# A change to a kernel

A Trainium2 kernel in raw Bass for eight cores. Each change is traced through the code before it is run; then its result is given, and at the end why.

## The inputs

From the reference program:

~~~python
kernel_name = 'mk_seq_postln_d1_jaxref_1024_7f197d'
~~~

The reference program's inputs, by name, type and shape, before any split over the cores:

~~~text
L0_attn_x: float32 [8, 2048, 1024]
L0_attn_W_qkv: float32 [3072, 1024]
L0_attn_b_qkv: float32 [3072]
L0_attn_W_gate: float32 [1024, 1024]
L0_attn_b_gate: float32 [1024]
L0_ffn_wqkv: float32 [2, 1024, 1536]
L0_ffn_q_scale: float32 [2, 64]
L0_ffn_k_scale: float32 [2, 64]
L0_ffn_wo: float32 [2, 512, 1024]
L0_ffn_ln_g: float32 [2, 1024]
L0_ffn_ln_b: float32 [2, 1024]
L0_ffn_w1: float32 [2, 1024, 5460]
L0_ffn_b1: float32 [2, 5460]
L0_ffn_w2: float32 [2, 2730, 1024]
L0_ffn_b2: float32 [2, 1024]
~~~

## The kernel

This version passes the check below. Parts that the changes do not touch are left out, as marked.

~~~python
import numpy as np
import ml_dtypes
from contextlib import ExitStack
import concourse.bass as bass
import concourse.mybir as mybir
from concourse.alu_op_type import AluOpType as OP
from concourse.bass_utils import run_bass_kernel_spmd
F32 = mybir.dt.float32
BF16 = mybir.dt.bfloat16
FP16 = mybir.dt.float16
AX = mybir.AxisListType
AF = mybir.ActivationFunctionType
BB = ml_dtypes.bfloat16
T, D, DJ = 2048, 1024, 8
NB, BT = 4, 512
XW = 16 + BT
HEADS, DH, INNER = 8, 64, 512
WIN = 512
HID = 2730
NPC = 22
TAIL = HID - 21 * 128
QK_SCALE = 8.0
NSTEP = 8
NSLOT = 5
NLOAD = 19
C_K, C_V, C_G, C_Q = 0, 8, 16, 24
C_L, C_LW = 32, 70
O_B1A, O_B1G, O_B2, O_LG, O_LB, O_KS, O_QS = 0, 22, 44, 52, 60, 68, 69
N_VEC = C_L + 2 * C_LW
SEM_NAMES = (
# ... lines 31 to 33 left out
    "k_sb", "kv", "cum", "carry", "t1", "g_lin", "g_exp", "g_ln", "gate", "gated", "s_sum",
    "l_sq", "l_m2", "l_var", "l_ln", "l_rs", "l_mr", "l_mul", "l_ap", "h_mul", "h_ap", "hn", "halo",
    "x1_st0", "x1_st1", "x1_st2", "x1_st3",
    "z_sq", "ss_ln", "rn", "zn", "rot_a", "rot_b", "roped", "v_sb",
# ... lines 38 to 41 left out
def weave(main, side, lo=0.0, hi=1.0):
    out, n, k = [], len(main), 0
    for i, p in enumerate(main):
        out.append(p)
        f = ((i + 1) / n - lo) / (hi - lo)
        upto = len(side) if i == n - 1 else max(0, min(len(side), int(round(f * len(side)))))
        out += side[k:upto]
        k = max(k, upto)
    return out
def a0_pieces(b, m0=0, m1=DJ, split=False):
    return [(k, b, m, x) for m in range(m0, m1) for x in "GKVQ"
            for k in (("a0h", "a0") if split else ("a0",))]
def ln_stats(kind, i):
    out = [("lq", kind, i, 0)]
    for j in range(DJ):
        if j + 1 < DJ:
            out.append(("lq", kind, i, j + 1))
        out.append(("lst", kind, i, j))
    return out + [("lch", kind, i)]
# ... lines 61 to 78 left out
    def spread(u, share):
        nonlocal k
        at = u + share if u < 16 else 16 + 1.6 * share if u == 16 else 17.6 + 0.4 * share
        upto = int(len(fill) * at / 18 + 1e-6)
        out.extend(fill[k:upto])
        k = max(k, upto)
# ... lines 85 to 106 left out
def w1_pieces(n):
    return [("w1", n, c, x) for c in range(NPC - 1) for x in "ga"] + [("w1", n, NPC - 1, "t")]
def w2_pieces(n):
    return [("w2", n, dc, pc) for dc in range(DJ) for pc in range(NPC)]
# ... lines 111 to 164 left out
class Prog:
    def __init__(self, nc):
        self.nc = nc
        self.st = ExitStack()
        self.order = build_order()
        self._number()
        self._declare_dram()
        self._alloc()
        self.S = {n: self.st.enter_context(nc.semaphore(n)) for n in SEM_NAMES}
    def _number(self):
        self.F, self.RB, self.SQ = {}, {}, {}
        self.LQ, self.LAP, self.HC, self.NAP = {}, {}, {}, {}
        self.AI = {}
        filled = sq = lq = ap = halo = hap = 0
        self.HAP = {}
        attn = False
        banks, opened = [0, 1, 2], set()
        for p in self.order:
# ... lines 183 to 205 left out
            if k in ("lq", "qk"):
                self.SQ[p] = sq % 4
                sq += 1
            if k == "lch":
                self.LQ[p[1:]] = lq
                self.LAP[p[1:]] = ap
                self.HAP[p[1:]] = hap
# ... lines 213 to 228 left out
        for p in self.order:
            if p[0] in ("lq", "lst"):
                self.LQ[p[1:3]] = self.LQ[p[1], p[2]]
    def _declare_dram(self):
        nc = self.nc
        def inp(name, shape, dt=F32):
            return nc.dram_tensor(name, shape, dt, kind="ExternalInput").ap()
# ... lines 236 to 248 left out
        self.dout = nc.dram_tensor("outT", [D, T], F32, kind="ExternalOutput").ap()
        self.dx1 = nc.dram_tensor("x1h", [NB, 128, DJ * BT], BF16, kind="Internal").ap()
    def sb(self, name, cols, dtype=BF16):
        return self.st.enter_context(self.nc.sbuf_tensor(name, [128, cols], dtype))
    def _alloc(self):
# ... lines 254 to 261 left out
        self.TAB = self.sb("TAB", 4 * BT, FP16)
        self.SQB = self.sb("SQB", 4 * BT)
        self.RN = self.sb("RN", 2 * BT, F32)
        self.ZN = self.sb("ZN", 2 * BT, FP16)
        self.RA = self.sb("RA", 2 * BT, FP16)
        self.RBT = self.sb("RBT", BT, FP16)
        self.P = self.sb("P", 2 * 1280)
        self.PT = self.sb("PT", 2 * 1280)
        self.MASK = self.sb("MASK", 256)
        self.NM = self.sb("NM", 4, F32)
        self.DEN = self.sb("DEN", 4, F32)
        self.RC = self.sb("RC", 2, F32)
        self.V1 = self.sb("V1", BT, F32)
        self.R = self.sb("R", BT, F32)
        self.MR = self.sb("MR", BT, F32)
        self.RH, self.MRH = (self.R[:].bitcast(BF16)[:, BT * k:BT * (k + 1)] for k in range(2))
        self.TMP = self.sb("TMP", 2 * BT, F32)
        self.SB = self.sb("SB", DJ * BT)
        self.OB = self.SB[:].bitcast(F32)
        self.HN = self.sb("HN", DJ * BT)
        self.GT = self.sb("GT", 2 * BT)
        self.X1 = self.sb("X1", DJ * BT)
        f = self.X1[:].bitcast(F32)
        self.KV, self.CS, self.E = f[:, 0:512], f[:, 512:1024], f[:, 1024:1536]
        self.T1, self.T2 = self.X1[:, 3072:3584], self.X1[:, 3584:4096]
        self.KB, self.GS = self.GT[:, 0:512], self.GT[:, 512:1024]
        self.VEC = self.sb("VEC", N_VEC, F32)
        self.GB = self.sb("GB", 8, F32)
        self.QS = self.sb("QS", 2, F32)
        self.CAR = self.sb("CAR", 8, F32)
        self.CST = self.sb("CST", 4, F32)
        self.ONEM = self.sb("ONEM", 128)
        self.BD = self.sb("BD", 128)
        self.EYE = self.sb("EYE", 128)
        self.SW = self.sb("SW", 128, FP16)
        ps = self.st.enter_context(self.nc.psum_tensor("pR", [128, 3 * 512], F32))
        self.pS = self.st.enter_context(self.nc.psum_tensor("pS", [128, 2048], F32))
        self.pO = self.st.enter_context(self.nc.psum_tensor("pO", [128, 512], F32))
        self.ring = [ps[:, 512 * k:512 * (k + 1)] for k in range(3)]
        self.pT = ps[:, 1024:1536].bitcast(BF16)
        self.XTv = self.XT[:].rearrange("p (j b n) -> p j b n", j=DJ, b=NB)
    def x(self, j, b, shift=0):
        o = (j * NB + b) * XW + 16 - shift
        return self.XT[:, o:o + BT]
    def xs(self, j, b):
        return self.x(j, b, 1 if j >= 4 else 0)
    def xj(self, j0, j1, b, shift=0):
        return self.XTv[:, j0:j1, b, 16 - shift:XW - shift]
    def zbuf(self, t, c):
        return t[:, BT * (c % 2):BT * (c % 2 + 1)]
    def slot(self, i):
        return self.WA[:, 4096 * (i % NSLOT):4096 * (i % NSLOT + 1)]
    def hg(self, c):
        o = 4096 * NSLOT + 512 * c
        return self.WA[:, o:o + 512]
    def sbank(self, k):
        return self.pS[:, 512 * k:512 * (k + 1)]
    def vec(self, l, o):
        c = C_L + C_LW * l + o
        return self.VEC[:, c:c + 1]
    def kt(self, g, slot, lo, hi):
        o = (g * 2 + slot) * BT
        return self.KT[:, o + lo:o + hi]
    def asum(self, b):
        return self.HN if b == 1 else self.SB
    def lsrc(self, kind, i, j):
        if kind == "A":
            return self.asum(i)[:, BT * j:BT * (j + 1)]
        if kind == "F":
            return self.xs(j, i % NB)
        return self.x(j, i)
    @staticmethod
    def window(n, t):
        return (4 - t if n % NB else 0), t + 1
    def pe(self, e):
        S, F = self.S, self.F
        free = [None, None, None]
        halved = None
        n_sc = n_zn = n_ss = n_ro = n_ln = n_ot = 0
        for p in self.order:
            k = p[0]
# ... lines 343 to 346 left out
                bank = self.ring[r]
            if k in ("a0", "a0h"):
                _, b, m, x = p
                i = self.AI[b, m]
                r = self.RB[p[1:]]
                bank = self.ring[r]
                rest = k == "a0" and halved == p[1:]
                if not rest:
                    if free[r]:
                        e.wait_ge(S[free[r][0]], free[r][1])
                    if m == 0 and x == "G":
                        e.wait_ge(S[f"x_in{b}"], 16)
                    if b == 0 and x == "G":
                        e.wait_ge(S[f"wa_in{m}"], 16)
                    if b == 0 and m == 0 and x in "KQ":
                        e.wait_ge(S["wa_kv0" if x == "K" else "wa_q0"], 16)
                w0 = 4096 * m + 1024 * "KVGQ".index(x)
                for j in range(4 if rest else 0, 4 if k == "a0h" else DJ):
                    if b == 0 and m == 0 and x == "G" and j == 4:
                        e.wait_ge(S["x_in0b"], 16)
                    ins = e.matmul(bank, self.WA[:, w0 + 128 * j:w0 + 128 * (j + 1)], self.x(j, b),
                                   start=(j == 0), stop=(j == DJ - 1))
                if k == "a0h":
                    halved = p[1:]
                else:
                    ins.then_inc(S["filled"], 1)
                    free[r] = ({"K": "k_sb", "V": "kv", "G": "g_lin", "Q": "t1"}[x], i + 1)
            elif k == "lst":
                _, kind, i, j = p
                q = self.LQ[kind, i]
                if j == 0:
                    e.wait_ge(S["const_in"], 80)
                    if n_sc:
                        e.wait_ge(S["p_exp"], 2 * n_sc)
                    if n_zn:
                        e.wait_ge(S["zn"], n_zn)
                        e.wait_ge(S["ss_ln"], n_ss)
                    if q:
                        e.wait_ge(S["l_mr"], q)
                e.wait_ge(S["l_sq"], 8 * q + j + 1)
                sq = self.SQ["lq", kind, i, j]
                e.matmul(self.sbank(2), self.ONEM[:], self.lsrc(kind, i, j),
                         start=(j == 0), stop=(j == DJ - 1))
                e.matmul(self.sbank(3), self.ONEM[:], self.SQB[:, BT * sq:BT * (sq + 1)],
                         start=(j == 0), stop=(j == DJ - 1)).then_inc(S["filled"], 1)
                n_ln = q + 1
            elif k == "qk":
                _, n, c = p
                l, b = n // NB, n % NB
                if c == 0:
                    if l == 0:
                        e.wait_ge(S["l_ap"], self.NAP["lap", b, 3])
                        e.wait_ge(S["wqkv_in"], 48)
                        e.wait_ge(S["prep"], 6)
                        if b:
                            e.wait_ge(S["halo"], self.HC["x1", b])
                    else:
                        e.wait_ge(S["x3"], 8 * (b + 1))
                        e.wait_ge(S["wqkv_in"], 96)
                        if b:
                            e.wait_ge(S["halo"], self.HC["x3", b])
                    if n_sc:
                        e.wait_ge(S["p_exp"], 2 * n_sc)
                if c == 2 and n_ln:
                    e.wait_ge(S["l_mr"], n_ln)
                if c >= 3:
                    e.wait_ge(S["zn"], 8 * n + c - 2)
                elif n:
                    e.wait_ge(S["zn"], 8 * n)
                for j in range(DJ):
                    o = 1024 * c + 128 * j
                    ins = e.matmul(self.sbank(c % 3), self.WQKV[:, o:o + 128], self.xs(j, b),
                                   start=(j == 0), stop=(j == DJ - 1))
                ins.then_inc(S["filled"], 1)
            elif k == "ss":
                _, n, c = p
                e.wait_ge(S["z_sq"], 8 * n + c + 1)
                if c == 0:
                    if n_ln:
                        e.wait_ge(S["l_mr"], n_ln)
                if n_ss:
                    e.wait_ge(S["ss_ln"], n_ss)
                q = self.SQ["qk", n, c]
                e.matmul(self.sbank(3), self.BD[:], self.SQB[:, BT * q:BT * (q + 1)],
                         start=True, stop=True).then_inc(S["filled"], 1)
                n_ss += 1
            elif k == "ro":
                n_ro += 1
            elif k == "zs":
                _, n, c = p
                e.wait_ge(S["zn"], 8 * n + c + 1)
                if n_ro:
                    e.wait_ge(S["rot_b"], n_ro)
                if c == 0 and n_ot:
                    e.wait_ge(S["o_sb"], n_ot)
                e.matmul(self.pO[:], self.SW[:], self.zbuf(self.ZN, c),
                         start=True, stop=True).then_inc(S["filled"], 1)
                n_zn += 1
            elif k == "v":
                _, n, t = p
                b = n % NB
                for j in range(DJ):
                    ins = e.matmul(bank, self.xs(j, b)[:, 128 * t:128 * (t + 1)],
                                   self.WQKV[:, 8192 + 512 * j:8192 + 512 * (j + 1)],
                                   start=(j == 0), stop=(j == DJ - 1))
                ins.then_inc(S["filled"], 1)
                free[r] = ("v_sb", 4 * n + t + 1)
            elif k == "sc":
                _, n, u = p
                g, t = u // 4, u % 4
                before, own = self.window(n, t)
                last = before + own - 1
                cuts = sorted({0, before, last, last + 1} | ({1} if before else set())
                              | ({4} if last >= 4 else set()))
                parts = [(1 - n % 2, 128 * (t + a), 128 * (t + z), 128 * a) if a < before else
                         (n % 2, 128 * (a - before), 128 * (z - before), 128 * a)
                         for a, z in zip(cuts, cuts[1:])]
                edges = [(0, 0)] if before else []
                edges.append((128, 128 * last))
                for hd in range(2):
                    if u == 0:
                        e.wait_ge(S["zn"], 8 * n + 8)
                        if hd:
                            e.wait_ge(S["ss_ln"], 8 * n + 8)
                    if hd and n_ln:
                        e.wait_ge(S["l_mr"], n_ln)
                    if n_sc:
                        e.wait_ge(S["p_exp"], 2 * n_sc - 1 + hd)
                    for m0, o in edges:
                        e.matmul(self.pS[:, 1024 * hd + o:1024 * hd + o + 128], self.EYE[:],
                                 self.MASK[:, m0:m0 + 128], start=True, stop=False)
                if t == 0:
                    e.wait_ge(S["roped"], 8 * n + 2 * g + 2)
                for i, (kslot, lo, hi, o) in enumerate(parts):
                    ends = i == len(parts) - 1 or parts[i + 1][3] // 512 > o // 512
                    for hd in range(2):
                        h = slice(64 * hd, 64 * hd + 64)
                        ins = e.matmul(self.pS[:, 1024 * hd + o:1024 * hd + o + hi - lo],
                                       self.QT[h, BT * g + 128 * t:BT * g + 128 * (t + 1)],
                                       self.kt(g, kslot, lo, hi)[h, :], start=False, stop=ends)
                ins.then_inc(S["filled"], 1)
                n_sc += 1
            elif k == "tp":
                _, n, u, hd = p
                U = 16 * n + u
                w = 128 * sum(self.window(n, u % 4))
                e.wait_ge(S["p_norm"], 2 * U + hd + 1)
                for c in range(w // 128):
                    o = 1280 * (U % 2) + w * hd + 128 * c
                    ins = e.transpose(self.pT[:, 128 * c:128 * (c + 1)], self.P[:, o:o + 128],
                                      self.EYE[:])
                ins.then_inc(S["filled"], 1)
                free[2] = ("pt_b" if hd else "pt_a", U + 1)
            elif k == "av":
                _, n, u = p
                g, t = u // 4, u % 4
                U = 16 * n + u
                if u < 4:
                    e.wait_ge(S["v_sb"], 4 * n + t + 1)
                if t == 0:
                    if n_ot:
                        e.wait_ge(S["o_sb"], n_ot)
                    e.wait_ge(S["rot_b"], n_ro)
                e.wait_ge(S["pt_a"], U + 1)
# ... lines 511 to 566 left out
    def act(self, e):
        S, F = self.S, self.F
# ... lines 569 to 571 left out
        for p in self.order:
# ... lines 573 to 580 left out
            elif k == "a0" and p[3] == "G":
                i = self.AI[p[1], p[2]]
                e.wait_ge(S["filled"], F[p])
                if i:
                    e.wait_ge(S["gate"], i)
                e.activation(self.E, self.ring[self.RB[p[1:]]], AF.Relu,
                             bias=self.GB[:, p[2]:p[2] + 1]).then_inc(S["g_lin"], 1)
                e.wait_ge(S["g_lin"], i + 1)
                e.activation(self.E, self.E, AF.Exp, bias=self.CST[:, 0:1],
                             scale=-1.0).then_inc(S["g_exp"], 1)
                e.wait_ge(S["g_exp"], i + 1)
                e.activation(self.E, self.E, AF.Ln, bias=self.CST[:, 1:2]).then_inc(S["g_ln"], 1)
                e.wait_ge(S["g_ln"], i + 1)
                if i:
                    e.wait_ge(S["gated"], i)
                e.activation(self.GS, self.E, AF.Exp, scale=-1.0).then_inc(S["gate"], 1)
            elif k == "lq":
                _, kind, i, j = p
                q = self.LQ[kind, i]
                if kind == "A":
                    e.wait_ge(S["s_sum"], self.AI[i, j] + 1)
                elif kind == "F":
                    e.wait_ge(S["x2"], 8 * i + j + 1)
                    if j == 4 and i % NB:
                        e.wait_ge(S["halo"], self.HC["x2", i])
                else:
                    e.wait_ge(S["x3"], 8 * (NB + i) + j + 1)
                s = self.SQ[p]
                if sq_user[s]:
                    e.wait_ge(S["filled"], sq_user[s])
                e.activation(self.SQB[:, BT * s:BT * (s + 1)], self.lsrc(kind, i, j),
                             AF.Square).then_inc(S["l_sq"], 1)
                sq_user[s] = F["lst", kind, i, j]
            elif k == "lch":
                _, kind, i = p
                q = self.LQ[kind, i]
                e.wait_ge(S["filled"], F["lst", kind, i, DJ - 1])
                if q:
                    e.wait_ge(S["l_rs"], q)
                e.activation(self.V1[:], self.sbank(2), AF.Square).then_inc(S["l_m2"], 1)
                e.wait_ge(S["l_var"], q + 1)
                e.activation(self.V1[:], self.V1[:], AF.Ln).then_inc(S["l_ln"], 1)
                e.wait_ge(S["l_ln"], q + 1)
                if self.HAP[kind, i]:
                    e.wait_ge(S["h_ap"], self.HAP[kind, i])
                if self.LAP[kind, i]:
                    e.wait_ge(S["l_ap"], self.LAP[kind, i])
                e.activation(self.RH if kind == "F" else self.R[:], self.V1[:], AF.Exp,
                             scale=-0.5).then_inc(S["l_rs"], 1)
            elif k == "qk":
                _, n, c = p
                s = self.SQ[p]
                e.wait_ge(S["filled"], F[p])
                if sq_user[s]:
                    e.wait_ge(S["filled"], sq_user[s])
                e.activation(self.SQB[:, BT * s:BT * (s + 1)], self.sbank(c % 3),
                             AF.Square).then_inc(S["z_sq"], 1)
                sq_user[s] = F["ss", n, c]
            elif k == "ss":
                _, n, c = p
                m = 8 * n + c
                rn = self.RN[:, BT * (c % 2):BT * (c % 2 + 1)]
                e.wait_ge(S["filled"], F[p])
                if m >= 2:
                    e.wait_ge(S["zn"], m - 1)
                e.activation(rn, self.sbank(3), AF.Ln, bias=self.CST[:, 2:3]).then_inc(S["ss_ln"], 1)
                e.wait_ge(S["ss_ln"], m + 1)
                e.activation(rn, rn, AF.Exp, scale=-0.5).then_inc(S["rn"], 1)
            elif k == "v":
                _, n, t = p
                vt = 4 * (n % 2) + t
                e.wait_ge(S["filled"], F[p])
                e.copy(self.V[:, BT * vt:BT * (vt + 1)],
                       self.ring[self.RB[p]]).then_inc(S["v_sb"], 1)
            elif k == "sc":
                _, n, u = p
                U = 16 * n + u
                w = 128 * sum(self.window(n, u % 4))
                for hd in range(2):
                    cc = 2 * (U % 2) + hd
                    e.wait_ge(S["s_min"], 2 * U + hd + 1)
                    if hd == 0 and U >= 2:
                        e.wait_ge(S["filled"], F["tp", n, u - 2, 1] if u >= 2 else F["tp", n - 1, u + 14, 1])
                    e.activation(self.P[:, 1280 * (U % 2) + w * hd:1280 * (U % 2) + w * (hd + 1)],
                                 self.pS[:, 1024 * hd:1024 * hd + w], AF.Exp,
                                 bias=self.NM[:, cc:cc + 1], scale=-1.0,
                                 accum_out=self.DEN[:, cc:cc + 1]).then_inc(S["p_exp"], 1)
            elif k == "tp" and p[3] == 1:
                _, n, u, _ = p
                U = 16 * n + u
# ... lines 671 to 691 left out
    def dve(self, e):
        S, F = self.S, self.F
        halo = 0
        e.wait_ge(S["vec_in"], 16)
        e.tensor_scalar(self.GB[:], self.VEC[:, C_G:C_G + 8], 80.0, None,
                        op0=OP.add).then_inc(S["prep"], 1)
        for l in range(2):
            e.tensor_scalar_mul(self.QS[:, l:l + 1], self.vec(l, O_QS),
# ... lines 700 to 703 left out
        e.memset(self.XTv[:, 4:8, 0, 15:16], 0.0).then_inc(S["prep"], 1)
        e.wait_ge(S["prep"], 6)
        for p in self.order:
            k = p[0]
            if k == "a0" and p[3] == "V":
                _, b, m, _ = p
                i = self.AI[b, m]
                e.wait_ge(S["filled"], F[p])
                e.wait_ge(S["k_sb"], i + 1)
                if i:
                    e.wait_ge(S["cum"], i)
                e.scalar_tensor_tensor(self.KV, self.ring[self.RB[p[1:]]],
                                       self.VEC[:, C_V + m:C_V + m + 1], self.KB,
                                       op0=OP.add, op1=OP.mult).then_inc(S["kv"], 1)
                e.wait_ge(S["kv"], i + 1)
                if i:
                    e.wait_ge(S["t1"], i)
                if b:
                    e.wait_ge(S["carry"], self.AI[b - 1, m] + 1)
                e.tensor_tensor_scan(self.CS, self.CST[:, 1:2].broadcast_to((128, BT)), self.KV,
                                     self.CAR[:, m:m + 1] if b else 0.0,
                                     op0=OP.mult, op1=OP.add).then_inc(S["cum"], 1)
                e.wait_ge(S["cum"], i + 1)
                e.tensor_copy(self.CAR[:, m:m + 1], self.CS[:, BT - 1:BT]).then_inc(S["carry"], 1)
            elif k == "a0" and p[3] == "Q":
                _, b, m, _ = p
                i = self.AI[b, m]
                e.wait_ge(S["filled"], F[p])
                e.wait_ge(S["cum"], i + 1)
                if i:
                    e.wait_ge(S["gated"], i)
                e.scalar_tensor_tensor(self.T1, self.ring[self.RB[p[1:]]],
                                       self.VEC[:, C_Q + m:C_Q + m + 1], self.CS,
                                       op0=OP.add, op1=OP.mult).then_inc(S["t1"], 1)
            elif k == "lch":
                _, kind, i = p
                q = self.LQ[kind, i]
                e.wait_ge(S["l_m2"], q + 1)
                e.scalar_tensor_tensor(self.V1[:], self.sbank(3), 1e-5, self.V1[:],
                                       op0=OP.add, op1=OP.subtract).then_inc(S["l_var"], 1)
                e.wait_ge(S["l_rs"], q + 1)
                if self.HAP[kind, i]:
                    e.wait_ge(S["h_ap"], self.HAP[kind, i])
                if self.LAP[kind, i]:
                    e.wait_ge(S["l_ap"], self.LAP[kind, i])
                if kind == "F":
                    e.tensor_tensor(self.MRH, self.sbank(2), self.RH,
                                    op=OP.mult).then_inc(S["l_mr"], 1)
                else:
                    e.tensor_tensor(self.MR[:], self.sbank(2), self.R[:],
                                    op=OP.mult).then_inc(S["l_mr"], 1)
            elif k == "lap":
                _, b, jp = p
                a = self.NAP[p]
                tmp = self.TMP[:].rearrange("p (j n) -> p j n", j=2)
                if a > 1:
                    e.wait_ge(S["l_ap"], a - 1)
                e.tensor_tensor(tmp, self.asum(b)[:].rearrange("p (j n) -> p j n", j=DJ)[:, 2 * jp:2 * jp + 2, :],
                                self.R[:].unsqueeze(1).broadcast_to((128, 2, BT)),
                                op=OP.mult).then_inc(S["l_mul"], 1)
                e.wait_ge(S["l_mul"], a)
                e.wait_ge(S["l_mr"], self.LQ["A", b] + 1)
                e.tensor_tensor(self.xj(2 * jp, 2 * jp + 2, b), tmp,
                                self.MR[:].unsqueeze(1).broadcast_to((128, 2, BT)),
                                op=OP.subtract).then_inc(S["l_ap"], 1)
                if jp == 3 and b < NB - 1:
                    e.wait_ge(S["l_ap"], a)
                    e.tensor_copy(self.XTv[:, 4:8, b + 1, 15:16],
                                  self.XTv[:, 4:8, b, XW - 1:XW]).then_inc(S["halo"], 1)
                    halo += 1
            elif k == "hn":
                _, n, j, step = p
                l, b = n // NB, n % NB
                a = 8 * n + j + 1
                hj = self.HN[:, BT * j:BT * (j + 1)]
                if step == 0:
                    if n == 0:
                        e.wait_ge(S["l_ap"], self.NAP["lap", 1, 3])
                    else:
                        e.wait_ge(S["filled"], F["w1", n - 1, NPC - 1, "t"])
                    e.wait_ge(S["l_rs"], self.LQ["F", n] + 1)
                    e.wait_ge(S["x2"], 8 * n + 8)
                    if j >= 4 and b:
                        e.wait_ge(S["halo"], self.HC["x2", n])
                    e.tensor_tensor(hj, self.xs(j, b), self.RH, op=OP.mult).then_inc(S["h_mul"], 1)
                elif step == 1:
                    e.wait_ge(S["h_mul"], a)
                    e.wait_ge(S["l_mr"], self.LQ["F", n] + 1)
                    e.tensor_tensor(hj, hj, self.MRH, op=OP.subtract).then_inc(S["h_ap"], 1)
                else:
                    e.wait_ge(S["h_ap"], a)
                    e.tensor_scalar(hj, hj, self.vec(l, O_LG + j), self.vec(l, O_LB + j),
                                    op0=OP.mult, op1=OP.add).then_inc(S["hn"], 1)
            elif k == "zn":
                _, n, c = p
                l, m = n // NB, 8 * n + c
                e.wait_ge(S["rn"], m + 1)
                zn, ra = self.zbuf(self.ZN, c), self.zbuf(self.RA, c)
                if m >= 2:
                    e.wait_ge(S["roped"], m - 1)
                scale = self.vec(l, O_KS) if c % 2 == 0 else self.QS[:, l:l + 1]
                e.scalar_tensor_tensor(zn, self.sbank(c % 3), scale,
                                       self.RN[:, BT * (c % 2):BT * (c % 2 + 1)],
                                       op0=OP.mult, op1=OP.mult).then_inc(S["zn"], 1)
                e.wait_ge(S["zn"], m + 1)
                if c == 0:
                    e.wait_ge(S["tab_in"], 16 * (n + 1))
                o = BT * (2 if c % 2 == 0 else 0)
                e.tensor_tensor(ra, zn, self.TAB[:, o:o + BT],
                                op=OP.mult).then_inc(S["rot_a"], 1)
            elif k == "ro":
                _, n, c = p
                m = 8 * n + c
                g = c // 2
                o = BT * (3 if c % 2 == 0 else 1)
                e.wait_ge(S["filled"], F["zs", n, c])
                if m:
                    e.wait_ge(S["roped"], m)
                e.tensor_tensor(self.RBT[:], self.pO[:], self.TAB[:, o:o + BT],
                                op=OP.mult).then_inc(S["rot_b"], 1)
                e.wait_ge(S["rot_a"], m + 1)
                e.wait_ge(S["rot_b"], m + 1)
                dst = self.kt(g, n % 2, 0, BT) if c % 2 == 0 else self.QT[:, BT * g:BT * (g + 1)]
                e.tensor_tensor(dst, self.zbuf(self.RA, c), self.RBT[:], op=OP.add).then_inc(S["roped"], 1)
            elif k == "sc":
                _, n, u = p
                U = 16 * n + u
                w = 128 * sum(self.window(n, u % 4))
                for hd in range(2):
# ... lines 833 to 835 left out
                    if hd == 0 and U >= 2:
                        e.wait_ge(S["p_exp"], 2 * U - 2)
                    e.tensor_reduce(self.NM[:, cc:cc + 1], self.pS[:, 1024 * hd:1024 * hd + w],
                                    axis=AX.X, op=OP.min).then_inc(S["s_min"], 1)
            elif k == "nm":
                _, n, u = p
                U = 16 * n + u
# ... lines 843 to 849 left out
                for hd in range(2):
                    o = 1280 * (U % 2) + w * hd
                    e.tensor_scalar(self.P[:, o:o + w], self.P[:, o:o + w], self.RC[:, hd:hd + 1],
                                    None, op0=OP.mult).then_inc(S["p_norm"], 1)
            elif k == "tp" and p[3] == 0:
                _, n, u, _ = p
                U = 16 * n + u
# ... lines 857 to 860 left out
            elif k == "wo":
# ... lines 862 to 874 left out
                e.tensor_tensor(self.x(m, b), self.ring[self.RB[p]], self.x(m, b),
                                op=OP.add).then_inc(S["x2"], 1)
            elif k == "hal":
                _, n = p
# ... lines 879 to 892 left out
            elif k == "w1" and p[3] != "g":
                _, n, c, x = p
                m = NPC * n + c
                wd = 128 if x == "a" else TAIL
                g0 = BT * (m % 2)
                e.wait_ge(S["filled"], F[p])
                e.wait_ge(S["gelu"], m + 1)
                e.scalar_tensor_tensor(self.hg(c)[0:wd, :], self.ring[self.RB[p]][0:wd, :],
                                       self.vec(n // NB, O_B1A + c)[0:wd, :],
                                       self.GT[0:wd, g0:g0 + BT],
                                       op0=OP.add, op1=OP.mult).then_inc(S["hg"], 1)
            elif k == "w2" and p[3] == NPC - 1:
                _, n, dc, _ = p
                b = n % NB
                e.wait_ge(S["filled"], F[p])
                if dc == 0:
                    e.wait_ge(S["x2"], 8 * n + 8)
                    if n >= NB:
                        e.wait_ge(S["y_add"], 2 * b + 2)
                    if b < NB - 1:
                        e.wait_ge(S["halo"], self.HC["x2", n + 1])
                xt = self.x(dc, b)
                e.scalar_tensor_tensor(xt, self.ring[self.RB[p[:3]]], self.vec(n // NB, O_B2 + dc), xt,
                                       op0=OP.add, op1=OP.add).then_inc(S["x3"], 1)
            elif k == "yadd":
                _, b, h = p
                if h == 0:
                    e.wait_ge(S["h_ap"], 8 * (NB + b) + 8)
                    e.wait_ge(S["x1_ld"], 16 * (b + 1))
                    if b < NB - 1:
                        e.wait_ge(S["halo"], self.HC["x2", NB + b + 1])
                xv = self.xj(4 * h, 4 * h + 4, b)
                e.tensor_tensor(xv, xv, self.X1[:, 2048 * h:2048 * (h + 1)].rearrange(
                    "p (j n) -> p j n", j=4), op=OP.add).then_inc(S["y_add"], 1)
            elif k == "yap":
                _, b, j = p
                a = self.NAP[p]
                u = 2 * b + j // 4
                for jj in ((0, 1) if j == 0 else (j + 1,) if j + 1 < DJ else ()):
                    e.wait_ge(S["l_ap"], a - 1)
                    e.tensor_tensor(self.TMP[:, BT * (jj % 2):BT * (jj % 2 + 1)], self.x(jj, b),
                                    self.R[:], op=OP.mult).then_inc(S["l_mul"], 1)
                e.wait_ge(S["l_mul"], a)
                e.wait_ge(S["l_mr"], self.LQ["Y", b] + 1)
                if u:
                    e.wait_ge(S[f"out_st{j % 4}"], 16 * u)
                e.tensor_tensor(self.OB[:, BT * (j % 4):BT * (j % 4 + 1)],
                                self.TMP[:, BT * (j % 2):BT * (j % 2 + 1)], self.MR[:],
                                op=OP.subtract).then_inc(S["l_ap"], 1)
    def pool(self, e):
        S, F = self.S, self.F
        def x_load(b):
            e.dma_start(out=self.xj(0, DJ, b),
                        in_=self.dx[b].rearrange("p (j n) -> p j n", j=DJ)).then_inc(S[f"x_in{b}"], 16)
        def wqkv_load(l):
            for c in range(3):
                e.dma_start(out=self.WQKV[:, 4096 * c:4096 * (c + 1)],
                            in_=self.dwqkv[l][:, 4096 * c:4096 * (c + 1)]).then_inc(S["wqkv_in"], 16)
        def slot_load(i):
            n, q = i // NLOAD, i % NLOAD
            l, sem = n // NB, S[f"slot_in{i % NSLOT}"]
            if q < 11:
                w = 4096 if q < 10 else 3072
                e.dma_start(out=self.slot(i)[:, 0:w], in_=self.dw1[l, q][:, 0:w]).then_inc(sem, 16)
            else:
                e.dma_start(out=self.slot(i)[:, 0:128 * NPC],
                            in_=self.dw2[l, q - 11]).then_inc(sem, 16)
        def wa_load(m, lo, hi, sem):
            e.dma_start(out=self.WA[:, 4096 * m + lo:4096 * m + hi],
                        in_=self.dwa[m][:, lo:hi]).then_inc(S[sem], 16)
        wa_load(0, 2048, 3072, "wa_in0")
        for j0, sem in ((0, "x_in0"), (4, "x_in0b")):
            e.dma_start(out=self.xj(j0, j0 + 4, 0),
                        in_=self.dx[0][:, BT * j0:BT * (j0 + 4)].rearrange(
                            "p (j n) -> p j n", j=4)).then_inc(S[sem], 16)
        wa_load(0, 0, 2048, "wa_kv0")
        wa_load(0, 3072, 4096, "wa_q0")
        x_load(1)
        for m in range(1, 8):
            wa_load(m, 0, 4096, f"wa_in{m}")
        wqkv_load(0)
        x_load(2)
        x_load(3)
        e.dma_start(out=self.WO[:], in_=self.dwo[0]).then_inc(S["wo_in"], 16)
        for p in self.order:
            k = p[0]
            if k == "a0" and p[3] == "Q":
# ... lines 980 to 983 left out
                if i:
                    e.wait_ge(S["s_sum"], i)
                e.tensor_tensor(self.T2, self.T1, self.GS, op=OP.mult).then_inc(S["gated"], 1)
                e.wait_ge(S["gated"], i + 1)
                if b > 1:
                    e.wait_ge(S["l_ap"], self.NAP["lap", 2 * b - 4, m // 2])
                e.tensor_tensor(self.asum(b)[:, BT * m:BT * (m + 1)], self.T2, self.x(m, b),
                                op=OP.add).then_inc(S["s_sum"], 1)
                if b == NB - 1 and m < NSLOT:
                    e.wait_ge(S["filled"], F[p])
# ... lines 994 to 1010 left out
    def sp(self, e):
        S = self.S
        def x1_load(b):
            e.dma_start(out=self.X1[:], in_=self.dx1[b]).then_inc(S["x1_ld"], 16)
        e.dma_start(out=self.VEC[:], in_=self.dvec).then_inc(S["vec_in"], 16)
        e.dma_start(out=self.ONEM[:], in_=self.dones).then_inc(S["const_in"], 16)
        e.dma_start(out=self.BD[:], in_=self.dbd).then_inc(S["const_in"], 16)
        e.dma_start(out=self.EYE[:], in_=self.deye).then_inc(S["const_in"], 16)
# ... lines 1019 to 1049 left out
    def build(self):
        with self.nc.Block() as blk:
            blk.sync(self.sp)
            blk.gpsimd(self.pool)
            blk.tensor(self.pe)
            blk.vector(self.dve)
            blk.scalar(self.act)
        self.st.close()
def make_consts():
# ... lines 1059 to 1073 left out
    power = (tt - T // 2) / (WIN // 2)
    scale = np.concatenate([base[None, :] ** power[:, None]] * 2, axis=1)
    sgn = np.where(np.arange(DH) < 32, -1.0, 1.0)
    cs, sn = np.cos(freqs), np.sin(freqs) * sgn
    tabs = np.stack([cs * scale, sn * scale, cs / scale, sn / scale])
    tabs = np.concatenate([tabs, tabs], axis=2).transpose(2, 0, 1)
    c["rope"] = np.ascontiguousarray(
        tabs.reshape(128, 4, NB, BT).transpose(2, 0, 1, 3).reshape(NB, 128, 4 * BT)).astype(np.float16)
    return c
def build_and_run(in_maps):
    nc = bass.Bass("TRN2", target_bir_lowering=False, dynamic_dma_scratch_size=8192)
    Prog(nc).build()
    return run_bass_kernel_spmd(nc, in_maps, core_ids=list(range(len(in_maps))))
def make_in_maps(L0_attn_x, L0_attn_W_qkv, L0_attn_b_qkv, L0_attn_W_gate, L0_attn_b_gate,
# ... lines 1088 to 1119 left out
    for l in range(2):
# ... lines 1121 to 1128 left out
        v[:, O_KS] = np.tile(np.asarray(L0_ffn_k_scale)[l], 2)
        v[:, O_QS] = np.tile(np.asarray(L0_ffn_q_scale)[l], 2)
# ... lines 1131 to 1135 left out
def kernel(**inputs):
    in_maps = make_in_maps(**inputs)
    res = build_and_run(in_maps)
    return np.stack([np.asarray(r["outT"]).T for r in res.results])
~~~

## The check

Each version is built for the chip and then run in the instruction-level simulator with its race detector on. The run must end, and the outputs must be finite and agree with the reference within bounds. A version can fail by a data race, a semaphore race, a deadlock, NaN or inf, wrong values, a read of memory that it has not written, or a refusal by the build. The simulator fills memory that was never written with NaN and refuses most reads of bytes that still belong to an earlier tile.

## Change 1, to the kernel above

~~~diff
--- before.py
+++ after.py
@@ -297,6 +297,7 @@
         ps = self.st.enter_context(self.nc.psum_tensor("pR", [128, 3 * 512], F32))
         self.pS = self.st.enter_context(self.nc.psum_tensor("pS", [128, 2048], F32))
         self.pO = self.st.enter_context(self.nc.psum_tensor("pO", [128, 512], F32))
+        self.MEAN, self.MSQ = self.pS[0:64, 1024:1536], self.pS[64:128, 1024:1536]
         self.ring = [ps[:, 512 * k:512 * (k + 1)] for k in range(3)]
         self.pT = ps[:, 1024:1536].bitcast(BF16)
         self.XTv = self.XT[:].rearrange("p (j b n) -> p j b n", j=DJ, b=NB)
@@ -382,12 +383,12 @@
                         e.wait_ge(S["zn"], n_zn)
                         e.wait_ge(S["ss_ln"], n_ss)
                     if q:
-                        e.wait_ge(S["l_mr"], q)
+                        e.wait_ge(S["l_mr"], 2 * q)
                 e.wait_ge(S["l_sq"], 8 * q + j + 1)
                 sq = self.SQ["lq", kind, i, j]
-                e.matmul(self.sbank(2), self.ONEM[:], self.lsrc(kind, i, j),
+                e.matmul(self.MEAN, self.ONEM[:, 0:64], self.lsrc(kind, i, j),
                          start=(j == 0), stop=(j == DJ - 1))
-                e.matmul(self.sbank(3), self.ONEM[:], self.SQB[:, BT * sq:BT * (sq + 1)],
+                e.matmul(self.MSQ, self.ONEM[:, 64:128], self.SQB[:, BT * sq:BT * (sq + 1)],
                          start=(j == 0), stop=(j == DJ - 1)).then_inc(S["filled"], 1)
                 n_ln = q + 1
             elif k == "qk":
@@ -408,7 +409,7 @@
                     if n_sc:
                         e.wait_ge(S["p_exp"], 2 * n_sc)
                 if c == 2 and n_ln:
-                    e.wait_ge(S["l_mr"], n_ln)
+                    e.wait_ge(S["l_mr"], 2 * n_ln)
                 if c >= 3:
                     e.wait_ge(S["zn"], 8 * n + c - 2)
                 elif n:
@@ -421,9 +422,6 @@
             elif k == "ss":
                 _, n, c = p
                 e.wait_ge(S["z_sq"], 8 * n + c + 1)
-                if c == 0:
-                    if n_ln:
-                        e.wait_ge(S["l_mr"], n_ln)
                 if n_ss:
                     e.wait_ge(S["ss_ln"], n_ss)
                 q = self.SQ["qk", n, c]
@@ -469,7 +467,7 @@
                         if hd:
                             e.wait_ge(S["ss_ln"], 8 * n + 8)
                     if hd and n_ln:
-                        e.wait_ge(S["l_mr"], n_ln)
+                        e.wait_ge(S["l_mr"], 2 * n_ln)
                     if n_sc:
                         e.wait_ge(S["p_exp"], 2 * n_sc - 1 + hd)
                     for m0, o in edges:
@@ -616,17 +614,19 @@
                 q = self.LQ[kind, i]
                 e.wait_ge(S["filled"], F["lst", kind, i, DJ - 1])
                 if q:
-                    e.wait_ge(S["l_rs"], q)
-                e.activation(self.V1[:], self.sbank(2), AF.Square).then_inc(S["l_m2"], 1)
+                    e.wait_ge(S["l_rs"], 2 * q)
+                v = self.V1[64:128, :]
+                e.activation(v, self.MEAN, AF.Square).then_inc(S["l_m2"], 1)
                 e.wait_ge(S["l_var"], q + 1)
-                e.activation(self.V1[:], self.V1[:], AF.Ln).then_inc(S["l_ln"], 1)
+                e.activation(v, v, AF.Ln).then_inc(S["l_ln"], 1)
                 e.wait_ge(S["l_ln"], q + 1)
                 if self.HAP[kind, i]:
                     e.wait_ge(S["h_ap"], self.HAP[kind, i])
                 if self.LAP[kind, i]:
                     e.wait_ge(S["l_ap"], self.LAP[kind, i])
-                e.activation(self.RH if kind == "F" else self.R[:], self.V1[:], AF.Exp,
-                             scale=-0.5).then_inc(S["l_rs"], 1)
+                r = self.RH if kind == "F" else self.R[:]
+                for h in (0, 64):
+                    e.activation(r[h:h + 64, :], v, AF.Exp, scale=-0.5).then_inc(S["l_rs"], 1)
             elif k == "qk":
                 _, n, c = p
                 s = self.SQ[p]
@@ -739,18 +739,17 @@
                 _, kind, i = p
                 q = self.LQ[kind, i]
                 e.wait_ge(S["l_m2"], q + 1)
-                e.scalar_tensor_tensor(self.V1[:], self.sbank(3), 1e-5, self.V1[:],
+                v = self.V1[64:128, :]
+                e.scalar_tensor_tensor(v, self.MSQ, 1e-5, v,
                                        op0=OP.add, op1=OP.subtract).then_inc(S["l_var"], 1)
-                e.wait_ge(S["l_rs"], q + 1)
+                e.wait_ge(S["l_rs"], 2 * q + 1)
                 if self.HAP[kind, i]:
                     e.wait_ge(S["h_ap"], self.HAP[kind, i])
                 if self.LAP[kind, i]:
                     e.wait_ge(S["l_ap"], self.LAP[kind, i])
-                if kind == "F":
-                    e.tensor_tensor(self.MRH, self.sbank(2), self.RH,
-                                    op=OP.mult).then_inc(S["l_mr"], 1)
-                else:
-                    e.tensor_tensor(self.MR[:], self.sbank(2), self.R[:],
+                r, mr = (self.RH, self.MRH) if kind == "F" else (self.R[:], self.MR[:])
+                for h in (0, 64):
+                    e.tensor_tensor(mr[h:h + 64, :], self.MEAN, r[0:64, :],
                                     op=OP.mult).then_inc(S["l_mr"], 1)
             elif k == "lap":
                 _, b, jp = p
@@ -758,11 +757,12 @@
                 tmp = self.TMP[:].rearrange("p (j n) -> p j n", j=2)
                 if a > 1:
                     e.wait_ge(S["l_ap"], a - 1)
+                e.wait_ge(S["l_rs"], 2 * self.LQ["A", b] + 2)
                 e.tensor_tensor(tmp, self.asum(b)[:].rearrange("p (j n) -> p j n", j=DJ)[:, 2 * jp:2 * jp + 2, :],
                                 self.R[:].unsqueeze(1).broadcast_to((128, 2, BT)),
                                 op=OP.mult).then_inc(S["l_mul"], 1)
                 e.wait_ge(S["l_mul"], a)
-                e.wait_ge(S["l_mr"], self.LQ["A", b] + 1)
+                e.wait_ge(S["l_mr"], 2 * self.LQ["A", b] + 2)
                 e.tensor_tensor(self.xj(2 * jp, 2 * jp + 2, b), tmp,
                                 self.MR[:].unsqueeze(1).broadcast_to((128, 2, BT)),
                                 op=OP.subtract).then_inc(S["l_ap"], 1)
@@ -781,14 +781,14 @@
                         e.wait_ge(S["l_ap"], self.NAP["lap", 1, 3])
                     else:
                         e.wait_ge(S["filled"], F["w1", n - 1, NPC - 1, "t"])
-                    e.wait_ge(S["l_rs"], self.LQ["F", n] + 1)
+                    e.wait_ge(S["l_rs"], 2 * self.LQ["F", n] + 2)
                     e.wait_ge(S["x2"], 8 * n + 8)
                     if j >= 4 and b:
                         e.wait_ge(S["halo"], self.HC["x2", n])
                     e.tensor_tensor(hj, self.xs(j, b), self.RH, op=OP.mult).then_inc(S["h_mul"], 1)
                 elif step == 1:
                     e.wait_ge(S["h_mul"], a)
-                    e.wait_ge(S["l_mr"], self.LQ["F", n] + 1)
+                    e.wait_ge(S["l_mr"], 2 * self.LQ["F", n] + 2)
                     e.tensor_tensor(hj, hj, self.MRH, op=OP.subtract).then_inc(S["h_ap"], 1)
                 else:
                     e.wait_ge(S["h_ap"], a)
@@ -930,10 +930,11 @@
                 u = 2 * b + j // 4
                 for jj in ((0, 1) if j == 0 else (j + 1,) if j + 1 < DJ else ()):
                     e.wait_ge(S["l_ap"], a - 1)
+                    e.wait_ge(S["l_rs"], 2 * self.LQ["Y", b] + 2)
                     e.tensor_tensor(self.TMP[:, BT * (jj % 2):BT * (jj % 2 + 1)], self.x(jj, b),
                                     self.R[:], op=OP.mult).then_inc(S["l_mul"], 1)
                 e.wait_ge(S["l_mul"], a)
-                e.wait_ge(S["l_mr"], self.LQ["Y", b] + 1)
+                e.wait_ge(S["l_mr"], 2 * self.LQ["Y", b] + 2)
                 if u:
                     e.wait_ge(S[f"out_st{j % 4}"], 16 * u)
                 e.tensor_tensor(self.OB[:, BT * (j % 4):BT * (j % 4 + 1)],
~~~

### Trace

1. Hunks in order.
   - `_alloc`: views `MEAN = pS[0:64, 1024:1536]` and `MSQ = pS[64:128, 1024:1536]`. Both lie in the third bank of pS (sbank(2)), on quadrants 0-1 and 2-3. No new space.
   - `pe`/`lst`: wait becomes `2 * q`; the two matmuls use 64 columns of ONEM each and write MEAN and MSQ. sbank(3) is no longer written here.
   - `pe`/`qk`: the c == 2 wait is doubled.
   - `pe`/`ss`: the `l_mr` wait at c == 0 is removed.
   - `pe`/`sc`: the hd == 1 wait is doubled.
   - `act`/`lch`: V1 is used only on partitions 64-127; two Exps write halves of R or RH; `l_rs` rises by 2 per norm.
   - `dve`/`lch`: variance on 64 rows; `l_rs` wait is 2q+1; two multiplies write halves of MR or MRH; `l_mr` rises by 2.
   - `lap`, `hn`, `yap`: waits become 2·LQ+2, with new `l_rs` waits in `lap` and `yap`.

2. Are the matmuls legal, and do the shapes fit? `self.ONEM[:, 0:64]` is K=128 by M=64, the moving operand is 128 by 512, and the output is 64 by 512 fp32, which is 2 KiB, one bank. MSQ starts at partition 64, a multiple of 32, so its column tile is 64. Each output row is a sum over all 128 contraction rows, the same value ONEM gave on every partition before, provided ONEM is constant, as its name and its old use for a broadcast mean imply (`make_consts` is partly left out).

3. Two accumulation groups are now open at once in one bank. For j=0 MEAN starts, then MSQ starts; for j=1 to 7 both add. Does MSQ's start wipe MEAN's written bits? The Trainium skill's PSUM page says that a starting matmul clears bits over the 2 KiB bank times the 32-partition quadrants it writes, and that groups in different quadrants of one bank are independent. MEAN has quadrants 0-1, MSQ 2-3, both full quadrants with no remainder, so MEAN at j=1 adds to j=0. Both use row position 0, so the row-tile conflict does not arise; different column tiles may share a bank.

4. Does `filled` still announce both sums? Only the MSQ matmul at each j increments, after the MEAN matmul. The TensorE page of the Trainium skill states that matmuls start and complete in program order, so a wait on F["lst", kind, i, 7] covers MEAN too. The SQB reuse wait uses the same count, and the number of increments per `lst` is unchanged.

5. Run `lch` for q=0. ACT waits `filled`, reads MEAN on partitions 0-63 and writes V1[64:128], `l_m2`=1. DVE waits `l_m2` ≥ 1, reads MSQ and V1, both 64-127, writes V1[64:128], `l_var`=1. ACT waits that, does Ln in place, `l_ln`=1, waits, then Exp to r[0:64] (`l_rs`=1) and r[64:128] (`l_rs`=2). DVE waits `l_rs` ≥ 1, multiplies MEAN by r[0:64] twice, to mr[0:64] and mr[64:128], giving `l_mr`=2. The reads of r touch only the half finished at count 1. All rows read in V1 were written by the Square, so no unwritten row is met.

6. Middle trip, q=5: the Square waits `l_rs` ≥ 10, which is both Exps of norms 0 to 4, so V1 is not overwritten under the second Exp. DVE waits 11, the first Exp of norm 5; both Exps come from one in-order engine, so no other increment can supply it. For the last norm Q, its users wait 2Q+2, exactly the total.

7. Could the second Exp, still writing r[64:128], collide with DVE? The multiplies read only r[0:64] and write mr. For kind F, RH and MRH share R's bytes but occupy bf16 columns 0-511 and 512-1023, disjoint. The next full-height readers are `lap`, `hn` step 0 and `yap`: each now waits `l_rs` ≥ 2·LQ+2 before its R or RH read. The reads of MR or MRH wait `l_mr` ≥ 2·LQ+2. Every printed consumer is covered.

8. Overwriting R and MR: both Exps come after the `h_ap` and `l_ap` waits of ACT, both multiplies after those of DVE. HAP and LAP are numbers of finished readers and did not change meaning, as `h_ap` and `l_ap` still rise once per piece.

9. When does PE rewrite bank 2? `lst` j=0 waits `l_mr` ≥ 2q, which means both multiplies of every earlier norm are done. The Square's read of MEAN precedes `l_m2`, and DVE's read of MSQ precedes `l_var`, which precede `l_rs` and thus the multiplies. `qk` c == 2 and `sc` hd == 1 wait `2 * n_ln` with n_ln = q+1, again the full total. Within a norm, ACT reads bank 2 before `l_m2` and DVE afterwards, so the two engines do not meet there.

10. The removed `ss` wait: what did it protect? `ss` writes sbank(3), which `lst` used to fill and DVE used to read. Now no `lst` or `lch` line names sbank(3). Remaining users of it are `ss` itself (guarded by `ss_ln` ≥ n_ss) and `sc` hd 1 with widths up to 640 columns, 1024 to 1663. Could an `ss` overtake the score reads? `qk` c == 0 waits `p_exp` ≥ 2·n_sc, and PE takes the `ss` after its `qk` since it needs that `z_sq`. `sc` at u == 0, hd 1 still waits `ss_ln` ≥ 8n+8. The `lst` wait on `ss_ln` is now stricter than needed, harmless.

11. Operand rules. ACT Square reads PSUM partitions 0-63 and writes SBUF 64-127; the second Exp goes 64 to 64 and the first 64 to 0. Starts are multiples of 32 with 64 rows. The DVE multiply has one PSUM input and one SBUF input, both starting at 0; the variance has PSUM 64 and SBUF 64. Only one tensor input is from PSUM, and no instruction has two SBUF inputs in different quadrants. The Trainium skill's model of starting quadrants allows input and output to differ (such an instruction is merely held).

12. Can new waits deadlock? ACT's second Exp waits for nothing after the first. DVE's added `l_rs` waits depend only on that Exp, which is preceded by the same guards as the first. PE's doubled waits depend on both DVE multiplies, which have no wait between them.

13. Left-out parts of `pe`, `act`, `dve`, `pool` and `sp` may name `l_rs` or `l_mr`; nothing printed shows an old-scale wait remaining, and the printed readers of R, MR, RH and MRH are all rescaled.

14. Weighing: the riskiest new access is the second, interleaved group MSQ in MEAN's bank, closed by the quadrant-wise zero region; next is the full-height read of R after a DVE wait for only 2q+1, closed by the added `e.wait_ge(S["l_rs"], 2 * self.LQ["A", b] + 2)` and its siblings. No printed line leads to a fault, so the forecast is that the version passes.

Verdict before the run: it passes the check (chance of passing: 86 in 100).

### Result

The version passed the check. It also gave the right result on a Trainium2 chip.

## Why change 1 passed

A near version failed with a data race:

~~~text
RaceCondition: Single-core race (core 0)
READ(R) without proper synchronization with prior op WRITE(R) which is Activation instruction #77, but this READ is only synchronized with Activation instructions through #76.
Prior Instruction I-18432 : ACT Activation out=[dt.float32@R_set+32768:[[512, 64], [1, 512]]] in=[dt.float32@V1_set+32768:[[512, 64], [1, 512]], 0, -0.5, 0] func=ActivationFunctionType.Exp  update:S[l_rs]++1
Current Instruction I-13879 : DVE TensorTensor out=[dt.float32@TMP_set:[[1024, 128], [1, 1024]]] in=[dt.bfloat16@SB_set:[[4096, 128], [1, 1024]], dt.float32@R_set:[[512, 128], [0, 2], [1, 512]]] op=AluOpType.mult  update:S[l_mul]++1
~~~

From that version to this one:

~~~diff
--- before.py
+++ after.py
@@ -423,7 +423,4 @@
                 _, n, c = p
                 e.wait_ge(S["z_sq"], 8 * n + c + 1)
-                if c == 0:
-                    if n_ln:
-                        e.wait_ge(S["l_mr"], 2 * n_ln)
                 if n_ss:
                     e.wait_ge(S["ss_ln"], n_ss)
@@ -761,4 +758,5 @@
                 if a > 1:
                     e.wait_ge(S["l_ap"], a - 1)
+                e.wait_ge(S["l_rs"], 2 * self.LQ["A", b] + 2)
                 e.tensor_tensor(tmp, self.asum(b)[:].rearrange("p (j n) -> p j n", j=DJ)[:, 2 * jp:2 * jp + 2, :],
                                 self.R[:].unsqueeze(1).broadcast_to((128, 2, BT)),
@@ -933,4 +931,5 @@
                 for jj in ((0, 1) if j == 0 else (j + 1,) if j + 1 < DJ else ()):
                     e.wait_ge(S["l_ap"], a - 1)
+                    e.wait_ge(S["l_rs"], 2 * self.LQ["Y", b] + 2)
                     e.tensor_tensor(self.TMP[:, BT * (jj % 2):BT * (jj % 2 + 1)], self.x(jj, b),
                                     self.R[:], op=OP.mult).then_inc(S["l_mul"], 1)
~~~

It could most easily have broken at the full-height reads of R. The change splits one 128-row Exp into two of 64 rows. DVE's multiplies wait only for the first, `2 * q + 1`, since they read `r[0:64, :]`. In the unchanged kernel the single Exp met DVE's `q + 1` wait in `lch`, and DVE's later reads of R were covered by that.

The near version shows the gap. Its `lap` multiply (I-13879) reads R on 128 partitions while the Exp that writes `R_set+32768` (row 64 on, at 512 elements a row) is Activation #77; DVE was synchronized only through #76, likely the first-half Exp. This version adds `e.wait_ge(S["l_rs"], 2 * self.LQ["A", b] + 2)`, the count after both halves. `yap` gets the same wait for "Y"; no message names that pair, so its race is not run. `hn` already waited `+ 2`. The deciding rule, that a read needs proper synchronization with every prior write of what it reads, comes from the message.

The other risk, two open groups in one bank, is closed by a skill-page rule: MEAN fills quadrants 0-1 and MSQ 2-3, and a starting matmul clears only the quadrants it writes. The chip run was right.

The trace in hindsight. Step 7 decided it: it asked whether the second Exp, writing `r[64:128]`, could still run under a full-height read, and closed it with the added `l_rs` waits; the near version's message is that very race. Only the aside that ends step 11 is false: in that model a Vector instruction is held when an operand's start quadrant differs from the one last read or last written in that memory, and its input is never compared with its output. The operands are legal all the same, so the verdict did not turn on it. Step 3 rightly closed the shared bank by quadrants. Step 2 rested partly on the left-out `make_consts` for the contents of ONEM, step 8 on HAP and LAP from the partly printed `_number`, and steps 10 and 13 on unseen lines naming no old-scale wait or other user of sbank(3). The pass leaves no sign of such a line.

To carry over. When one write is split into two that each raise the semaphore, check each reader of the full buffer for the count after the second write; an earlier wait on the same engine that needed only the first half no longer covers it.
